# A change to a kernel

A Trainium2 kernel in raw Bass. Each change is traced through the code before it is run; then its result is given, and at the end why.

## The inputs

From the reference program:

~~~python
kernel_name = 'mk_adj_ffn_d1_adj_r2_5acef4'
~~~

The reference program's inputs, by name, type and shape:

~~~text
x: float32 [32, 256, 128]
adj: float32 [32, 256, 256]
L0_gnn_Wq: float32 [128, 128]
L0_gnn_Wk: float32 [128, 128]
L0_gnn_Wv: float32 [128, 128]
L0_gnn_Wo: float32 [128, 128]
L0_gnn_bo: float32 [128]
L0_ffn_Wg: float32 [8, 128]
L0_ffn_bg: float32 [8]
L0_ffn_W1: float32 [8, 512, 128]
L0_ffn_b1: float32 [8, 512]
L0_ffn_W2: float32 [8, 128, 512]
L0_ffn_b2: float32 [8, 128]
~~~

## The kernel

This version passes the check below. Parts that the changes do not touch are left out, as marked.

~~~python
from contextlib import ExitStack
import concourse.bass as bass
from concourse import mybir
P = 128
F32 = mybir.dt.float32
BF16 = mybir.dt.bfloat16
U32 = mybir.dt.uint32
I32 = mybir.dt.int32
ALU = mybir.AluOpType
ACT = mybir.ActivationFunctionType
AX = mybir.AxisListType
ds = bass.ds
HEADS = 8
SLOTS = 2
# ... lines 15 to 19 left out
DMA = 16
def wait_apart(eng, waited, sem, value):
    if isinstance(value, int):
        if value > 0:
            eng.wait_ge(sem, value)
        return
    eng.wait_ge(sem, value)
    eng.sem_inc(waited, 1)
class Chain:
    def __init__(self, eng, sem, waited):
        self.eng, self.sem, self.waited = eng, sem, waited
# ... lines 31 to 36 left out
        self.i, self.k = None, 0
    def value(self):
        return self.n + self.k if self.i is None else self.i * self.per + (self.n + self.k)
    def count(self, ins):
        ins.then_inc(self.sem, 1)
# ... lines 42 to 53 stand in the diff
    def __call__(self, t, i, u, off):
        if isinstance(t, int):
            i, u = (t + off) // 4, (t + off) % 4 - off
        if self.at is not i:
            at = self.table[0:1, i:i + 1] if isinstance(i, int) else self.table[0:1, ds(i, 1)]
            self.at, self.word = i, self.eng.value_load(at, min_val=0, max_val=2 ** 18 - 1)
        return (self.word >> (3 * (u + off + 1))) & 7
def adj_moe_kernel(nc, x, adj, Wq, Wk, Wv, Wo, bo, Wg, bg, W1, b1, W2, b2, out):
    NB, N, D = x.shape
    E, F, _ = W1.shape
    HD = D // HEADS
    NC = N // P
    NT = NB * NC
    T = NT * P
    FC = F // P
    HG = 4
    VW = P // HG
    GR = NC * HEADS // 2
    KS = len(Q_PARTS) * HD
    ROW = D + 2
    CAP = T + P
    NTILES = (SLOTS * T + E * (P - 1)) // P
    NTILES += -NTILES % 4
    SURPLUS = NTILES - SLOTS * T // P
# ... lines 78 to 81 left out
    xs = nc.dram_tensor("routed_rows", [E * CAP + SURPLUS * P, ROW], F32, kind="Internal").ap()
    ys = nc.dram_tensor("slot_results", [SLOTS * T + PADS * P, D], F32, kind="Internal").ap()
    parts_dram = nc.dram_tensor("qk_parts", [2, P, PARTS, 2 * N], BF16, kind="Internal").ap()
# ... lines 85 to 87 left out
    with ExitStack() as ctx:
        def sb(name, shape, dt=F32):
            return ctx.enter_context(nc.sbuf_tensor(name, shape, dt))
        def sem(name):
            return ctx.enter_context(nc.semaphore(name))
        psS = ctx.enter_context(nc.psum_tensor("psS", [P, 2, 512], F32))
        psT = ctx.enter_context(nc.psum_tensor("psT", [P, 2, 512], F32))
        psO = ctx.enter_context(nc.psum_tensor("psO", [P, 512], F32))
        psX = ctx.enter_context(nc.psum_tensor("psX", [P, 512], F32))
        psQ = ctx.enter_context(nc.psum_tensor("psQ", [P, 512], F32))
        psR = ctx.enter_context(nc.psum_tensor("psR", [P, 512], F32))
        ident = sb("ident", [P, P])
# ... lines 100 to 105 stand in the diff
        wT = sb("wT", [P, 4, P])
        wg_raw = sb("wg_raw", [E, D])
        wgT = sb("wgT", [P, E])
        bo_bc = sb("bo_bc", [P, D])
        bg_bc = sb("bg_bc", [P, E])
# ... lines 111 to 115 left out
        w2T = sb("w2T", [P, E * FC * D])
        xin = sb("xin", [P, 2, NC * D])
        adj_in = sb("adj_in", [P, 2, NC * N])
        x1 = sb("x1", [P, NT * D])
# ... lines 120 to 125 stand in the diff
        qk = sb("qk", [P, 2 * N])
        rest = sb("rest", [P, 2 * N])
        parts = sb("parts", [P, 2, PARTS, 2 * N], BF16)
        qp = sb("qp", [KS, 2, HEADS, N], BF16)
        kp = sb("kp", [KS, 2, HEADS, N], BF16)
        vaug = sb("vaug", [P, 2, NC, HEADS, VW])
        adjT = sb("adjT", [P, 2, NC, N])
        nmax = sb("nmax", [P, 4, 2])
# ... lines 134 to 136 left out
        rec = sb("rec", [P, 16])
        on = sb("on", [P, NC * D])
        onT = sb("onT", [P, NC * D])
        stats2 = sb("stats2", [P, NC, 6])
# ... lines 141 to 146 stand in the diff
        top = sb("top", [P, NC, 8])
        topi = sb("topi", [P, NC, 8], U32)
        topf = sb("topf", [P, NC, SLOTS])
        onehot = sb("onehot", [P, NC, SLOTS, E])
        member = sb("member", [P, NC, E], BF16)
        gap = sb("gap", [P, NC])
        egap = sb("egap", [P, NC])
        den2 = sb("den2", [P, NC])
        base = sb("base", [P, E])
        posn = sb("posn", [P, NC, E])
        possel = sb("possel", [P, NC, SLOTS, E])
        posf = sb("posf", [P, NC, SLOTS])
        posi = sb("posi", [P, 2, NC * SLOTS], U32)
        dest = sb("dest", [P, NC, SLOTS])
# ... lines 161 to 198 left out
        s_dc = sem("s_dc")
        s_xin = [sem(f"s_xin{p}") for p in range(2)]
# ... lines 201 to 203 left out
        s_ln = sem("s_ln")
        s_rstd = sem("s_rstd")
        s_xn = sem("s_xn")
        s_xb = sem("s_xb")
        s_xTp = sem("s_xTp")
        s_xT = sem("s_xT")
# ... lines 210 to 213 left out
        s_v = sem("s_v")
        s_ap = sem("s_ap")
        s_a = sem("s_a")
        s_s = sem("s_s")
# ... lines 218 to 223 left out
        s_otp = sem("s_otp")
        s_on = sem("s_on")
        s_ontp = sem("s_ontp")
        s_ont = sem("s_ont")
        s_y = sem("s_y")
        s_ln2 = sem("s_ln2")
        s_rstd2 = sem("s_rstd2")
        s_x2 = sem("s_x2")
        s_x2c = sem("s_x2c")
        s_x2tp = sem("s_x2tp")
        s_x2t = sem("s_x2t")
        s_gate = sem("s_gate")
# ... lines 236 to 241 stand in the diff
        s_padd = sem("s_padd")
        s_tab = sem("s_tab")
        s_ac = sem("s_ac")
        s_w1 = sem("s_w1")
# ... lines 246 to 263 left out
        def ge_apart(eng, s, v):
            wait_apart(eng, s_waited, s, v)
        def group_of(m):
            return m // (GR // NC), 2 * (m % (GR // NC))
        def has(v, off, count):
            return not isinstance(v, int) or 0 <= v + off < count
        def ge(eng, s, v):
            if not isinstance(v, int) or v > 0:
                eng.wait_ge(s, v)
        def pipeline(eng, body, lo, first, times, step, hi, chains=()):
            for v in range(lo, first):
                body(v, v // step, v % step)
            with eng.Fori(0, times) as it:
                for chain, per in chains:
                    chain.enter(it, per)
                i = it + first // step
                for u in range(step):
                    body(it * step + (first + u), i, u)
            for chain, _ in chains:
                chain.leave(times)
# ... lines 284 to 290 stand in the diff
            return i + (par + off) // 2, (par + off) % 2
        def batch_of(view, b):
            return view[b] if isinstance(b, int) else view[ds(b, 1)].rearrange("o p c d -> (o p) c d")
        def tile_span(t, n):
            return slice(t * D, (t + n) * D) if isinstance(t, int) else ds(t * D, n * D)
# ... lines 296 to 298 left out
        def _(sp):
# ... lines 300 to 302 left out
            sp.dma_start(bo_bc[:, :], bo.unsqueeze(0).broadcast_to([P, D])).then_inc(s_w, DMA)
            sp.dma_start(bg_bc[:, :], bg.unsqueeze(0).broadcast_to([P, E])).then_inc(s_w, DMA)
# ... lines 305 to 308 left out
            def body(b, i, par):
                if has(b, 4, NB):
                    _, q = use(i, par, 4)
                    ge_apart(sp, s_xn, b + 3)
                    ge(sp, s_xb, b + 3)
                    sp.dma_start(chunks(xin[:, q, :]), batch_of(x_v, b + 4)).then_inc(s_xin[q], DMA)
                if has(b, 2, NB):
# ... lines 316 to 324 left out
                    for k in range(len(Q_PARTS)):
                        rows_k = slice(HD * k, HD * (k + 1))
                        sp.dma_start(qp[rows_k, q], src[Q_PARTS[k], :, :, 0:N]).then_inc(s_pack[q], DMA)
                        sp.dma_start(kp[rows_k, q], src[K_PARTS[k], :, :, N:2 * N]).then_inc(s_pack[q], DMA)
                if isinstance(b, int) and b == 1:
                    for e in range(WR):
                        expert_matrices(e)
                    sp.dma_start(b1_bc[:, :], b1.rearrange("e f -> (e f)").unsqueeze(0)
                                 .broadcast_to([P, E * F])).then_inc(s_b, DMA)
                    sp.dma_start(b2_bc[:, :], b2.rearrange("e f -> (e f)").unsqueeze(0)
                                 .broadcast_to([P, E * D])).then_inc(s_b, DMA)
# ... lines 336 to 341 left out
            for p in range(2):
                sp.wait_ge(s_sc[p], DMA * NC * SLOTS * (NB // 2))
            def body(t, i, u):
                if has(t, 0, NTILES):
# ... lines 346 to 349 left out
                    sp.dma_start(xr[:, u, :], xs[ds(first_row, P)]).then_inc(f_in[u], DMA)
            tiles(sp, body)
            for p in range(4):
                sp.wait_ge(f_sc[p], DMA * (NTILES // 4))
            ys_v = ys[0:SLOTS * T].rearrange("(g c p s) d -> g p c (s d)", c=CG, p=P, s=SLOTS)
            def body(g, i, u):
                ge_apart(sp, c_sum, g - 1)
                sp.dma_start(yin[:, u], ys_v[g] if isinstance(g, int) else
                             ys_v[ds(g, 1)].rearrange("o p c d -> (o p) c d")).then_inc(c_in[u], DMA)
            pipeline(sp, body, 0, 2, NT // CG // 2 - 1, 2, NT // CG)
        @block.gpsimd
        def _(pool):
# ... lines 362 to 364 left out
            link(g.affine_select(out=ident[:, :], in_=ident[:, :], compare_op=ALU.is_equal, fill=0.0,
                                 base=0, pattern=[[-1, P]], channel_multiplier=1))
            link(g.memset(before[:, :], 1.0))
            link(g.affine_select(out=before[:, :], in_=before[:, :], compare_op=ALU.is_gt, fill=0.0,
# ... lines 369 to 374 stand in the diff
            link(g.iota(padrow[:, :, D:D + 1].rearrange("p e o -> p (e o)"), pattern=[[P, PADS]], base=SLOTS * T,
                        channel_multiplier=1, allow_small_or_imprecise_dtypes=True))
            for tile, pattern, mult in ((iota_e[:, :], [[1, E]], 0), (base[:, :], [[CAP, E]], 0),
                                        (ebase[:, :], [[CAP, E]], 0), (part_i[:, :], [[1, 1]], 1),
                                        (iota_t[:, :], [[1, NTILES]], 0),
                                        (dest[:, :, :], [[SLOTS * P, NC], [1, SLOTS]], SLOTS)):
                link(g.iota(tile, pattern=pattern, base=0, channel_multiplier=mult,
                            allow_small_or_imprecise_dtypes=True))
            pool.dma_start(xs[E * CAP:E * CAP + SURPLUS * P].rearrange("(k p) r -> p k r", p=P),
                           padrow[:, E:PADS, :]).then_inc(s_padd, DMA)
# ... lines 385 to 395 stand in the diff
                if has(b, 2, NB):
                    h, q = use(i, par, 2)
                    pool.wait_ge(s_qk, b + 3)
                    link.count(g.tensor_tensor(rest[:, :], qk[:, :], parts[:, q, 0, :], ALU.subtract))
                    link(g.tensor_tensor(parts[:, q, 1, :], qk[:, :], parts[:, q, 0, :], ALU.subtract))
                    g.tensor_tensor(parts[:, q, 2, :], rest[:, :], parts[:, q, 1, :],
                                    ALU.subtract).then_inc(s_parts, 1)
# ... lines 403 to 418 stand in the diff
                                     padrow[:, e, :], None).then_inc(s_padd, DMA)
            def body(t, i, u):
                if has(t, -1, NTILES):
                    v = (u - 1) % 4
                    ge_apart(pool, f_yw, t)
                    g.indirect_dma_start(ys, bass.IndirectOffsetOnAxis(ap=yi[:, v:v + 1], axis=0),
                                         yw[:, v, :], None).then_inc(f_sc[v], DMA)
            tiles(pool, body)
        @block.scalar
        def _(act):
            s = nc.scalar
            act.wait_ge(s_const, 1)
            def exps(b, m, G):
                act.wait_ge(s_max, G + 1)
                ge(act, s_t, G - 1)
                for j in range(2):
                    ins = s.activation(ex[:, m % 2, j * N:(j + 1) * N], psS[:, m % 2, j * N:(j + 1) * N],
                                       ACT.Exp, bias=nmax[:, m % 4, j:j + 1])
                ins.then_inc(s_exp, 1)
            def body(b, i, par):
                for m in range(GR):
                    if m + 2 < GR and has(b, 0, NB) or m + 2 >= GR and has(b, 1, NB):
                        exps(b, (m + 2) % GR, b * GR + (m + 2))
                    if m == 0 and has(b, -1, NB):
                        act.wait_ge(s_av, GR * b)
                        s.activation(o_sb[:, :], psO[:, :], ACT.Copy).then_inc(s_o, 1)
                    if m == 0 and has(b, 2, NB):
# ... lines 446 to 454 stand in the diff
                        ge(act, s_parts, b + 2)
                        s.activation(qk[:, :], psQ[:, :], ACT.Copy).then_inc(s_ac, 1)
                        ge(act, s_store[q], DMA * h)
                        s.activation(parts[:, q, 0, :], psQ[:, :], ACT.Copy).then_inc(s_qk, 1)
                    if m == 3 and has(b, 1, NB):
                        _, q = use(i, par, 1)
# ... lines 461 to 467 stand in the diff
                        s.activation(onT[:, :], psR[:, 0:N], ACT.Copy).then_inc(s_ont, 1)
                    if m == 4 and has(b, 1, NB):
                        _, q = use(i, par, 1)
                        act.wait_ge(s_ap, b + 2)
# ... lines 472 to 482 stand in the diff
                s.activation(w2T[:, e * FC * D:(e + 1) * FC * D], psT[:, e % 2, :], ACT.Copy).then_inc(s_w2, 1)
            def body(t, i, u):
                if has(t, 2, NTILES):
                    act.wait_ge(f_xp, t + 3)
                    ge(act, f_h, t + 1)
                    s.activation(xrT[:, u % 2, :], (psX, psO)[u % 2][:, 0:P], ACT.Copy).then_inc(f_xT, 1)
                if has(t, 0, NTILES):
                    act.wait_ge(f_hp, t + 1)
                    ge(act, f_y, t - 1)
                    s.activation(hT[:, u % 2, :], psT[:, u % 2, :], ACT.Relu).then_inc(f_hT, 1)
            tiles(act, body)
            def body(g, i, u):
                act.wait_ge(c_sum, g + 1)
                src = x1[:, tile_span(g * CG, CG)].rearrange("p (c d) -> p c d", c=CG)
                dst = out_v[:, g * CG:(g + 1) * CG, :] if isinstance(g, int) else out_v[:, ds(g * CG, CG), :]
                act.dma_start(dst, src).then_inc(c_out, DMA)
            pipeline(act, body, 0, 2, NT // CG // 2 - 1, 2, NT // CG)
            act.wait_ge(c_out, DMA * (NT // CG))
        @block.vector
        def _(dve):
            v = nc.vector
            link = Chain(dve, s_dc, s_waited)
            dve.wait_ge(s_wt, 1)
            v.tensor_scalar(wT[:, 0, :], psS[:, 0, 0:P], float(HD) ** -0.5, None, ALU.mult).then_inc(s_wts, 1)
            v.tensor_copy(wT[:, 1:4, :].rearrange("p k o -> p (k o)"), psS[:, 0, P:4 * P]).then_inc(s_wts, 1)
# ... lines 508 to 601 stand in the diff
                        ge(dve, s_av, G - 1)
                        v.tensor_tensor(pT[:, m % 2, :].rearrange("p (j c q) -> p j c q", j=2, c=NC),
# ... lines 604 to 624 stand in the diff
            link(v.tensor_scalar(cnt_i[:, :], ntile[:, :], float(P - 1), None, ALU.add))
            link(v.tensor_scalar(cnt_t[:, :], cnt_i[:, :], 7, None, ALU.arith_shift_right))
            link(v.tensor_copy(ntile[:, :], cnt_t[:, :]))
            link(v.tensor_copy(endt[:, :], ntile[:, :]))
            for e in range(1, E):
                link(v.tensor_tensor(endt[:, e:e + 1], endt[:, e:e + 1], endt[:, e - 1:e], ALU.add))
            link(v.tensor_tensor(past[:, :, :], iota_t[:, :].unsqueeze(2).broadcast_to([1, NTILES, E]),
                                 endt[0:1, :].unsqueeze(1).broadcast_to([1, NTILES, E]), ALU.is_ge))
            link(v.tensor_reduce(te[:, :], past[:, :, :], AX.X, ALU.add))
            link(v.tensor_tensor(pastw[:, :, :], past[:, :, :],
                                 ntile[0:1, :].unsqueeze(1).broadcast_to([1, NTILES, E]), ALU.mult))
            link(v.tensor_reduce(tw[:, :], pastw[:, :, :], AX.X, ALU.add))
            link(v.tensor_tensor(ta[:, :], iota_t[:, :], tw[:, :], ALU.subtract))
            link(v.memset(tep[:, :], 0.0))
            link(v.tensor_scalar(tep[:, 1:NTILES + 1], te[:, :], float(E - 1), None, ALU.min))
            link(v.memset(packf[:, :], 0.0))
            for k in range(6):
                link(v.scalar_tensor_tensor(out=packf[:, :], in0=tep[:, k:k + NTILES - 3:4], scalar=float(E ** k),
# ... lines 643 to 645 left out
            v.scalar_tensor_tensor(out=tab_row[:, :], in0=ta[:, :], scalar=float(P), in1=tb[:, :],
                                   op0=ALU.mult, op1=ALU.add).then_inc(s_tab, 1)
            for e in range(E):
                dve.wait_ge(s_wp, 2 * e + 1)
                v.tensor_copy(w1T[:, e * F:(e + 1) * F], psS[:, e % 2, :]).then_inc(s_w1, 1)
# ... lines 651 to 653 left out
            def body(t, i, u):
                if has(t, 1, NTILES):
# ... lines 656 to 659 left out
                    v.tensor_tensor(hb[:, w, :], psS[:, w, :], b1_bc[:, ds(e * F, F)], ALU.add).then_inc(f_hb, 1)
# ... lines 661 to 665 left out
                if has(t, -1, NTILES):
# ... lines 667 to 671 left out
                    v.tensor_scalar(yw[:, r, :], yb[:, w, :], yp[:, r:r + 1], None,
                                    ALU.mult).then_inc(f_yw, 1)
            tiles(dve, body, [(link, 8)])
            def body(g, i, u):
# ... lines 676 to 678 left out
                v.tensor_tensor(r, ysum[:, u].rearrange("p c d -> p (c d)"), r, ALU.add).then_inc(c_sum, 1)
            pipeline(dve, body, 0, 2, NT // CG // 2 - 1, 2, NT // CG, [(link, 2)])
        @block.tensor
        def _(pe):
            t_ = nc.tensor
# ... lines 684 to 687 left out
            t_.transpose(psX[:, 0:E], wg_raw[:, :], ident[0:E, 0:E]).then_inc(s_wt, 1)
            pe.wait_ge(s_wts, 3)
            def scores(b, i, par, off, m, G):
# ... lines 691 to 694 left out
                qc, h0 = group_of(m)
# ... lines 696 to 698 left out
                ins.then_inc(s_s, 1)
            def transposes(b, m):
                G = b * GR + m
                pe.wait_ge(s_exp, G + 1)
# ... lines 703 to 706 left out
            def values(b, q, m, G):
                if m == 0:
                    pe.wait_ge(s_v, b + 1)
                    ge(pe, s_o, b)
                pe.wait_ge(s_mul, G + 1)
                qc, h0 = group_of(m)
                col = (qc * (HEADS // HG) + h0 // HG) * P
                for j in range(2):
                    r = VW * ((h0 + j) % HG)
                    for c in range(NC):
                        ins = t_.matmul(psO[r:r + VW, col:col + P], vaug[:, q, c, h0 + j, :],
# ... lines 718 to 720 left out
            def body(b, i, par):
                for m in range(GR):
                    if has(b, 0, NB):
                        transposes(b, m)
                    if m + 2 < GR and has(b, 0, NB):
                        scores(b, i, par, 0, m + 2, b * GR + (m + 2))
                    if m + 2 >= GR and has(b, 1, NB):
                        scores(b, i, par, 1, m + 2 - GR, b * GR + (m + 2))
                    if m == 0 and has(b, -1, NB):
# ... lines 730 to 739 stand in the diff
                    if m == 1 and has(b, 2, NB):
# ... lines 741 to 774 stand in the diff
                        pe.wait_ge(s_on, b)
                        for c in range(NC):
                            ins = t_.transpose(psR[:, c * P:(c + 1) * P], on[:, c * D:(c + 1) * D], ident[:, :])
                        ins.then_inc(s_ontp, 1)
                    if m == 4 and has(b, 1, NB):
# ... lines 780 to 785 stand in the diff
                                                   adj_in[:, q, c0 * N + c * P:c0 * N + (c + 1) * P], ident[:, :])
                        ins.then_inc(s_ap, 1)
                    if m == 4 and has(b, -1, NB):
                        pe.wait_ge(s_ont, b)
                        for c in range(NC):
# ... lines 791 to 808 stand in the diff
                ge(pe, s_w1, e - 1)
                for c in range(FC):
                    ins = t_.transpose(psS[:, e % 2, c * P:(c + 1) * P], w1_raw[:, e % WR, c * D:(c + 1) * D], ident[:, :])
                ins.then_inc(s_wp, 1)
                ge(pe, s_w2, e - 1)
                for c in range(FC):
                    ins = t_.transpose(psT[:, e % 2, c * P:(c + 1) * P], w2_raw[:, e % WR, c * P:(c + 1) * P], ident[:, :])
# ... lines 816 to 820 left out
            def body(t, i, u):
                if has(t, 2, NTILES):
                    w, r = u % 2, (u + 2) % 4
                    pe.wait_ge(f_in[r], DMA * (i + (u + 2) // 4 + 1))
                    ge(pe, f_xT, t + 1)
                    t_.transpose((psX, psO)[w][:, 0:P], xr[:, r, 0:D], ident[:, :]).then_inc(f_xp, 1)
                if has(t, 1, NTILES):
# ... lines 828 to 831 left out
                    t_.matmul(psS[:, w, :], xrT[:, w, :], w1T[:, ds(e * F, F)], start=True, stop=True).then_inc(f_h, 1)
# ... lines 833 to 868 left out
~~~

## The check

Each version is built for the chip and then run in the instruction-level simulator with its race detector on. The run must end, and the outputs must be finite and agree with the reference within bounds. A version can fail by a data race, a semaphore race, a deadlock, NaN or inf, wrong values, a read of memory that it has not written, or a refusal by the build. The simulator fills memory that was never written with NaN and refuses most reads of bytes that still belong to an earlier tile.

## Change 1, to the kernel above

~~~diff
--- before.py
+++ after.py
@@ -42,12 +42,13 @@
         self.k += 1
         if self.i is None:
             self.n, self.k = self.n + 1, 0
+    def after(self):
+        self.eng.wait_ge(self.sem, self.value())
+    def after_apart(self):
+        wait_apart(self.eng, self.waited, self.sem, self.value())
     def __call__(self, ins):
         self.count(ins)
-        self.eng.wait_ge(self.sem, self.value())
-    def apart(self, ins):
-        self.count(ins)
-        wait_apart(self.eng, self.waited, self.sem, self.value())
+        self.after()
 class Experts:
     def __init__(self, eng, table):
         self.eng, self.table, self.at, self.word = eng, table, None, None
@@ -100,6 +101,7 @@
         before = sb("before", [P, P], BF16)
         ones_bf = sb("ones_bf", [P, P], BF16)
         neg_half = sb("neg_half", [P, 2])
+        minus1 = sb("minus1", [P, 2])
         adj_eps = sb("adj_eps", [P, 1])
         iota_e = sb("iota_e", [P, E])
         w_raw = sb("w_raw", [P, 4, P])
@@ -120,6 +122,7 @@
         stats = sb("stats", [P, NC, 6])
         mv = sb("mv", [P, 2, NC, 2])
         rstd = sb("rstd", [P, 2, NC])
+        shift = sb("shift", [P, 2, NC])
         var_e = sb("var_e", [P, NC])
         xn = sb("xn", [P, 2, NC * D])
         xT = sb("xT", [P, 2, N])
@@ -141,6 +144,7 @@
         mv2 = sb("mv2", [P, NC, 2])
         var2 = sb("var2", [P, NC])
         rstd2 = sb("rstd2", [P, NC])
+        shift2 = sb("shift2", [P, NC])
         rows = sb("rows", [P, 2, NC, SLOTS, ROW])
         x2T = sb("x2T", [P, N])
         gate = sb("gate", [P, NC, E])
@@ -236,6 +240,8 @@
         s_top = sem("s_top")
         s_gexp = sem("s_gexp")
         s_rank = sem("s_rank")
+        s_gin = sem("s_gin")
+        s_rin = sem("s_rin")
         s_pos = sem("s_pos")
         s_sc = [sem(f"s_sc{p}") for p in range(2)]
         s_pad = sem("s_pad")
@@ -284,7 +290,7 @@
             for v in range(first + step * times, hi):
                 body(v, v // step, v % step)
         def batches(eng, body, chains=()):
-            pipeline(eng, body, -4, 2, (NB - 6) // 2, 2, NB + 2, chains)
+            pipeline(eng, body, -4, 4, (NB - 8) // 2, 2, NB + 3, chains)
         def tiles(eng, body, chains=()):
             pipeline(eng, body, -2, 4, NTILES // 4 - 2, 4, NTILES + 1, chains)
         def use(i, par, off):
@@ -369,6 +375,7 @@
                                  base=0, pattern=[[1, P]], channel_multiplier=-1))
             link(g.memset(ones_bf[:, :], 1.0))
             link(g.memset(neg_half[:, :], -0.5))
+            link(g.memset(minus1[:, :], -1.0))
             link(g.memset(adj_eps[:, :], ADJ_EPS))
             link(g.memset(vaug[:, :, :, :, :], 1.0))
             link(g.memset(padrow[:, :, :], 0.0))
@@ -385,11 +392,21 @@
             pool.sem_inc(s_const, 1)
             pool.wait_ge(s_w, DMA * 7)
             def body(b, i, par):
+                if has(b, -3, NB):
+                    _, q = use(i, par, -3)
+                    ge_apart(pool, s_pos, b - 2)
+                    for c in range(NC):
+                        for s in range(SLOTS):
+                            k = c * SLOTS + s
+                            g.indirect_dma_start(xs, bass.IndirectOffsetOnAxis(ap=posi[:, q, k:k + 1], axis=0),
+                                                 rows[:, q, c, s, :], None).then_inc(s_sc[q], DMA)
                 if has(b, 3, NB):
                     h, q = use(i, par, 3)
                     ge_apart(pool, s_ln, b + 4)
                     link(g.tensor_scalar(var_e[:, :], mv[:, q, :, 1], LN_EPS, None, ALU.add))
-                    g.tensor_tensor(rstd[:, q, :], var_e[:, :], neg_half[:, :], ALU.pow).then_inc(s_rstd, 1)
+                    link(g.tensor_tensor(rstd[:, q, :], var_e[:, :], neg_half[:, :], ALU.pow))
+                    link(g.tensor_tensor(shift[:, q, :], mv[:, q, :, 0], rstd[:, q, :], ALU.mult))
+                    g.tensor_tensor(shift[:, q, :], shift[:, q, :], minus1[:, :], ALU.mult).then_inc(s_rstd, 1)
                     pool.wait_ge(s_xin[q], DMA * (h + 1))
                     g.tensor_tensor(chunks(x1[:, tile_span((b + 3) * NC, NC)]), chunks(xin[:, q, :]),
                                     bo_bc[:, :].unsqueeze(1).broadcast_to([P, NC, D]), ALU.add).then_inc(s_xb, 1)
@@ -403,16 +420,10 @@
                 if has(b, -1, NB):
                     ge_apart(pool, s_ln2, b)
                     link(g.tensor_scalar(var2[:, :], mv2[:, :, 1], LN_EPS, None, ALU.add))
-                    g.tensor_tensor(rstd2[:, :], var2[:, :], neg_half[:, :], ALU.pow).then_inc(s_rstd2, 1)
-                if has(b, -2, NB):
-                    _, q = use(i, par, -2)
-                    ge_apart(pool, s_pos, b - 1)
-                    for c in range(NC):
-                        for s in range(SLOTS):
-                            k = c * SLOTS + s
-                            g.indirect_dma_start(xs, bass.IndirectOffsetOnAxis(ap=posi[:, q, k:k + 1], axis=0),
-                                                 rows[:, q, c, s, :], None).then_inc(s_sc[q], DMA)
-            batches(pool, body, [(link, 8)])
+                    link(g.tensor_tensor(rstd2[:, :], var2[:, :], neg_half[:, :], ALU.pow))
+                    link(g.tensor_tensor(shift2[:, :], mv2[:, :, 0], rstd2[:, :], ALU.mult))
+                    g.tensor_tensor(shift2[:, :], shift2[:, :], minus1[:, :], ALU.mult).then_inc(s_rstd2, 1)
+            batches(pool, body, [(link, 16)])
             pool.wait_ge(s_pad, 1)
             for e in range(E):
                 g.indirect_dma_start(xs, bass.IndirectOffsetOnAxis(ap=padi[:, e:e + 1], axis=0),
@@ -446,9 +457,6 @@
                         _, q = use(i, par, 2)
                         act.wait_ge(s_xTp, b + 3)
                         s.activation(xT[:, q, :], psX[:, 0:N], ACT.Copy).then_inc(s_xT, 1)
-                    if m == 0 and has(b, -2, NB):
-                        act.wait_ge(s_top, b - 1)
-                        s.activation(egap[:, :], gap[:, :], ACT.Exp).then_inc(s_gexp, 1)
                     if m == 1 and has(b, 2, NB):
                         h, q = use(i, par, 2)
                         act.wait_ge(s_qkp, b + 3)
@@ -461,7 +469,7 @@
                         act.wait_ge(s_vp, b + 2)
                         ge(act, s_av, GR * b)
                         s.activation(vaug[:, q, :, :, 0:HD],
-                                     psX[:, N:2 * N].rearrange("p (c h d) -> p c h d", c=NC, h=HEADS),
+                                     psX[:, 0:N].rearrange("p (c h d) -> p c h d", c=NC, h=HEADS),
                                      ACT.Copy).then_inc(s_v, 1)
                     if m == 3 and has(b, -1, NB):
                         act.wait_ge(s_ontp, b)
@@ -472,11 +480,31 @@
                         ge(act, s_mul, GR * b)
                         s.activation(adjT[:, q, :, :], psQ[:, :].rearrange("p (c k) -> p c k", c=NC),
                                      ACT.Identity, bias=adj_eps[:, 0:1]).then_inc(s_a, 1)
+                    if m == 4 and has(b, -2, NB):
+                        act.wait_ge(s_top, b - 1)
+                        s.activation(egap[:, :], gap[:, :], ACT.Exp).then_inc(s_gexp, 1)
+                    if m == 5 and has(b, 3, NB):
+                        _, q = use(i, par, 3)
+                        act.wait_ge(s_rstd, b + 4)
+                        ge(act, s_xTp, b + 2)
+                        for c in range(NC):
+                            ins = s.activation(xn[:, q, c * D:(c + 1) * D], xin[:, q, c * D:(c + 1) * D], ACT.Identity,
+                                               bias=shift[:, q, c:c + 1], scale=rstd[:, q, c:c + 1])
+                        ins.then_inc(s_xn, 1)
                     if m == 6 and has(b, -1, NB):
+                        h, q = use(i, par, -1)
+                        act.wait_ge(s_rstd2, b)
+                        ge(act, s_sc[q], DMA * NC * SLOTS * h)
+                        for c in range(NC):
+                            ins = s.activation(rows[:, q, c, 0, 0:D], x1[:, tile_span((b - 1) * NC + c, 1)],
+                                               ACT.Identity, bias=shift2[:, c:c + 1], scale=rstd2[:, c:c + 1])
+                        ins.then_inc(s_x2, 1)
+                    if m == 7 and has(b, -1, NB):
                         _, q = use(i, par, -1)
+                        act.wait_ge(s_x2, b)
+                        s.activation(rows[:, q, :, 1, 0:D], rows[:, q, :, 0, 0:D], ACT.Copy).then_inc(s_x2c, 1)
                         act.wait_ge(s_x2tp, b)
                         s.activation(x2T[:, :], psR[:, 0:N], ACT.Copy).then_inc(s_x2t, 1)
-                        s.activation(rows[:, q, :, 1, 0:D], rows[:, q, :, 0, 0:D], ACT.Copy).then_inc(s_x2c, 1)
             batches(act, body)
             for e in range(E):
                 act.wait_ge(s_wp, 2 * e + 2)
@@ -508,94 +536,56 @@
             v.tensor_copy(wgT[:, :], psX[:, 0:E]).then_inc(s_wts, 1)
             dve.wait_ge(s_const, 1)
             dve.wait_ge(s_w, DMA * 7)
-            def first_norm_stats(b, i, par):
-                h, q = use(i, par, 3)
-                ge_apart(dve, s_xin[q], DMA * (h + 1))
-                for c in range(NC):
-                    link.apart(v.bn_stats(stats[:, c, :], xin[:, q, c * D:(c + 1) * D]))
-                for c in range(NC):
-                    ins = v.bn_aggr(mv[:, q, c, :], stats[:, c, :])
-                    if c < NC - 1:
-                        link.apart(ins)
-                ins.then_inc(s_ln, 1)
-            def first_norm(b, i, par):
-                _, q = use(i, par, 3)
-                dve.wait_ge(s_rstd, b + 4)
-                ge(dve, s_xTp, b + 2)
-                for c in range(NC):
-                    ins = v.tensor_scalar(xn[:, q, c * D:(c + 1) * D], xin[:, q, c * D:(c + 1) * D],
-                                          mv[:, q, c, 0:1], rstd[:, q, c:c + 1], ALU.subtract, ALU.mult)
-                ins.then_inc(s_xn, 1)
-            def normalise(b):
-                dve.wait_ge(s_otp, b)
-                o = psR[:, :].rearrange("p (k w) -> p k w", w=VW)
-                link(v.reciprocal(rec[:, :].unsqueeze(2), o[:, :, HD:HD + 1]))
-                v.tensor_tensor(on[:, :].rearrange("p (k d) -> p k d", d=HD), o[:, :, 0:HD],
-                                rec[:, :].unsqueeze(2).broadcast_to([P, 16, HD]), ALU.mult).then_inc(s_on, 1)
-            def second_norm_stats(b):
-                dve.wait_ge(s_y, b)
-                dve.wait_ge(s_xb, b)
-                r = x1[:, tile_span((b - 1) * NC, NC)]
-                link.apart(v.tensor_tensor(r, psR[:, N:2 * N], r, ALU.add))
-                for c in range(NC):
-                    link.apart(v.bn_stats(stats2[:, c, :], x1[:, tile_span((b - 1) * NC + c, 1)]))
-                for c in range(NC):
-                    ins = v.bn_aggr(mv2[:, c, :], stats2[:, c, :])
-                    if c < NC - 1:
-                        link.apart(ins)
-                ins.then_inc(s_ln2, 1)
-            def second_norm(b, i, par):
-                h, q = use(i, par, -1)
-                dve.wait_ge(s_rstd2, b)
-                ge(dve, s_sc[q], DMA * NC * SLOTS * h)
-                for c in range(NC):
-                    ins = v.tensor_scalar(rows[:, q, c, 0, 0:D], x1[:, tile_span((b - 1) * NC + c, 1)],
-                                          mv2[:, c, 0:1], rstd2[:, c:c + 1], ALU.subtract, ALU.mult)
-                ins.then_inc(s_x2, 1)
-            def top_two(b):
-                dve.wait_ge(s_gate, b)
-                link.apart(v.tensor_tensor(gate[:, :, :], psR[:, N:N + NC * E].rearrange("p (c e) -> p c e", c=NC),
-                                     bg_bc[:, :].unsqueeze(1).broadcast_to([P, NC, E]), ALU.add))
-                for c in range(NC):
-                    link.apart(v.max(top[:, c, :], gate[:, c, :]))
-                for c in range(NC):
-                    link.apart(v.max_index(topi[:, c, :], top[:, c, :], gate[:, c, :]))
-                link(v.tensor_copy(topf[:, :, :], topi[:, :, 0:SLOTS]))
-                link(v.tensor_tensor(onehot[:, :, :, :],
-                                     iota_e[:, :].unsqueeze(1).unsqueeze(1).broadcast_to([P, NC, SLOTS, E]),
-                                     topf[:, :, :].unsqueeze(3).broadcast_to([P, NC, SLOTS, E]), ALU.is_equal))
-                link(v.tensor_tensor(gap[:, :], top[:, :, 1], top[:, :, 0], ALU.subtract))
-                v.tensor_tensor(member[:, :, :], onehot[:, :, 0, :], onehot[:, :, 1, :],
-                                ALU.add).then_inc(s_top, 1)
-            def places(b, i, par):
-                _, q = use(i, par, -2)
-                dve.wait_ge(s_gexp, b - 1)
-                link(v.tensor_scalar(den2[:, :], egap[:, :], 1.0, None, ALU.add))
-                link(v.reciprocal(rows[:, q, :, 0, D + 1:D + 2], den2[:, :].unsqueeze(2)))
-                link(v.tensor_tensor(rows[:, q, :, 1, D + 1:D + 2], rows[:, q, :, 0, D + 1:D + 2],
-                                     egap[:, :].unsqueeze(2), ALU.mult))
-                link(v.tensor_copy(rows[:, q, :, :, D:D + 1], dest[:, :, :].unsqueeze(3)))
-                link(v.tensor_scalar(dest[:, :, :], dest[:, :, :], float(SLOTS * N), None, ALU.add))
-                dve.wait_ge(s_rank, b - 1)
-                o = N + 32
-                link(v.tensor_tensor(posn[:, :, :], psR[:, o:o + NC * E].rearrange("p (c e) -> p c e", c=NC),
-                                     base[:, :].unsqueeze(1).broadcast_to([P, NC, E]), ALU.add))
-                link(v.tensor_tensor(base[:, :], psR[:, o + NC * E:o + NC * E + E], base[:, :], ALU.add))
-                link(v.tensor_tensor(possel[:, :, :, :], onehot[:, :, :, :],
-                                     posn[:, :, :].unsqueeze(2).broadcast_to([P, NC, SLOTS, E]), ALU.mult))
-                link(v.tensor_reduce(posf[:, :, :], possel[:, :, :, :], AX.X, ALU.add))
-                dve.wait_ge(s_x2c, b - 1)
-                v.tensor_copy(posi[:, q, :], posf[:, :, :].rearrange("p c s -> p (c s)")).then_inc(s_pos, 1)
             def body(b, i, par):
                 for m in range(GR):
+                    last, tail, front = has(b, -2, NB), has(b, -1, NB), has(b, 3, NB)
+                    _, q2 = use(i, par, -2)
+                    h3, q3 = use(i, par, 3)
+                    G = b * GR + m
                     if m + 2 < GR and has(b, 0, NB) or m + 2 >= GR and has(b, 1, NB):
-                        m2 = (m + 2) % GR
-                        dve.wait_ge(s_s, b * GR + (m + 3))
-                        v.tensor_reduce(nmax[:, m2 % 4, :], psS[:, m % 2, :].rearrange("p (j k) -> p j k", j=2),
+                        dve.wait_ge(s_s, G + 3)
+                        v.tensor_reduce(nmax[:, (m + 2) % 4, :], psS[:, m % 2, :].rearrange("p (j k) -> p j k", j=2),
                                         AX.X, ALU.max, negate=True).then_inc(s_max, 1)
+                    if m == 0 and front:
+                        ge_apart(dve, s_ln, b + 3)
+                        ge_apart(dve, s_xin[q3], DMA * (h3 + 1))
+                        for c in range(NC):
+                            link.count(v.bn_stats(stats[:, c, :], xin[:, q3, c * D:(c + 1) * D]))
+                    if m == 1 and last:
+                        link.after_apart()
+                        ge_apart(dve, s_gin, b - 1)
+                        for c in range(NC):
+                            link.count(v.max(top[:, c, :], gate[:, c, :]))
+                    if m == 2 and last:
+                        link.after()
+                        link.count(v.tensor_copy(topf[:, :, :], topi[:, :, 0:SLOTS]))
+                    if m == 3 and last:
+                        link.after()
+                        v.tensor_tensor(member[:, :, :], onehot[:, :, 0, :], onehot[:, :, 1, :],
+                                        ALU.add).then_inc(s_top, 1)
+                    if m == 3 and tail:
+                        if not last:
+                            link.after()
+                        v.tensor_tensor(on[:, :].rearrange("p (k d) -> p k d", d=HD),
+                                        psR[:, :].rearrange("p (k w) -> p k w", w=VW)[:, :, 0:HD],
+                                        rec[:, :].unsqueeze(2).broadcast_to([P, 16, HD]), ALU.mult).then_inc(s_on, 1)
+                    if m == 5 and tail:
+                        link.after_apart()
+                        for c in range(NC):
+                            link.count(v.bn_stats(stats2[:, c, :], x1[:, tile_span((b - 1) * NC + c, 1)]))
+                    if m == 6 and last:
+                        link.after()
+                        v.tensor_tensor(base[:, :], psX[:, NC * E:(NC + 1) * E], base[:, :], ALU.add).then_inc(s_rin, 1)
+                        dve.wait_ge(s_gexp, b - 1)
+                        link.count(v.tensor_scalar(den2[:, :], egap[:, :], 1.0, None, ALU.add))
+                        link.count(v.tensor_copy(rows[:, q2, :, :, D:D + 1], dest[:, :, :].unsqueeze(3)))
+                    if m == 7 and last:
+                        link.after()
+                        link.count(v.tensor_reduce(posf[:, :, :], possel[:, :, :, :], AX.X, ALU.add))
+                        link.count(v.tensor_tensor(rows[:, q2, :, 1, D + 1:D + 2], rows[:, q2, :, 0, D + 1:D + 2],
+                                                   egap[:, :].unsqueeze(2), ALU.mult))
                     if has(b, 0, NB):
-                        qc, _ = m // 4, 0
-                        G = b * GR + m
+                        qc, _ = group_of(m)
                         if m == 0:
                             dve.wait_ge(s_a, b + 1)
                         dve.wait_ge(s_t, G + 1)
@@ -604,21 +594,60 @@
                                         psT[:, m % 2, :].rearrange("p (j c q) -> p j c q", j=2, c=NC),
                                         adjT[:, par, :, qc * P:(qc + 1) * P].unsqueeze(1)
                                         .broadcast_to([P, 2, NC, P]), ALU.mult).then_inc(s_mul, 1)
-                    if m == 0 and has(b, 3, NB):
-                        first_norm_stats(b, i, par)
-                    if m == 1 and has(b, -2, NB):
-                        places(b, i, par)
-                    if m == 2 and has(b, -1, NB):
-                        normalise(b)
-                    if m == 2 and has(b, 3, NB):
-                        first_norm(b, i, par)
-                    if m == 4 and has(b, -1, NB):
-                        second_norm_stats(b)
-                    if m == 5 and has(b, -1, NB):
-                        second_norm(b, i, par)
-                    if m == 7 and has(b, -1, NB):
-                        top_two(b)
-            batches(dve, body, [(link, 2 * 25)])
+                    if m == 0 and last:
+                        dve.wait_ge(s_gate, b - 1)
+                        v.tensor_tensor(gate[:, :, :], psQ[:, 0:NC * E].rearrange("p (c e) -> p c e", c=NC),
+                                        bg_bc[:, :].unsqueeze(1).broadcast_to([P, NC, E]), ALU.add).then_inc(s_gin, 1)
+                    if m == 0 and front:
+                        link.after_apart()
+                        for c in range(NC):
+                            ins = v.bn_aggr(mv[:, q3, c, :], stats[:, c, :])
+                            if c < NC - 1:
+                                link.count(ins)
+                        ins.then_inc(s_ln, 1)
+                    if m == 1 and last:
+                        link.after_apart()
+                        for c in range(NC):
+                            link.count(v.max_index(topi[:, c, :], top[:, c, :], gate[:, c, :]))
+                    if m == 2 and last:
+                        link.after()
+                        link.count(v.tensor_tensor(
+                            onehot[:, :, :, :], iota_e[:, :].unsqueeze(1).unsqueeze(1).broadcast_to([P, NC, SLOTS, E]),
+                            topf[:, :, :].unsqueeze(3).broadcast_to([P, NC, SLOTS, E]), ALU.is_equal))
+                        link.count(v.tensor_tensor(gap[:, :], top[:, :, 1], top[:, :, 0], ALU.subtract))
+                    if m == 2 and tail:
+                        dve.wait_ge(s_otp, b)
+                        link.count(v.reciprocal(rec[:, :].unsqueeze(2),
+                                                psR[:, :].rearrange("p (k w) -> p k w", w=VW)[:, :, HD:HD + 1]))
+                    if m == 4 and tail:
+                        dve.wait_ge(s_y, b)
+                        dve.wait_ge(s_xb, b)
+                        x1_b = x1[:, tile_span((b - 1) * NC, NC)]
+                        link.count(v.tensor_tensor(x1_b, psR[:, N:2 * N], x1_b, ALU.add))
+                    if m == 5 and tail:
+                        link.after_apart()
+                        for c in range(NC):
+                            ins = v.bn_aggr(mv2[:, c, :], stats2[:, c, :])
+                            if c < NC - 1:
+                                link.count(ins)
+                        ins.then_inc(s_ln2, 1)
+                    if m == 5 and last:
+                        dve.wait_ge(s_rank, b - 1)
+                        ge(dve, s_rin, b - 2)
+                        link.count(v.tensor_tensor(posn[:, :, :], psX[:, 0:NC * E].rearrange("p (c e) -> p c e", c=NC),
+                                                   base[:, :].unsqueeze(1).broadcast_to([P, NC, E]), ALU.add))
+                    if m == 6 and last:
+                        link.after()
+                        link.count(v.tensor_tensor(possel[:, :, :, :], onehot[:, :, :, :],
+                                                   posn[:, :, :].unsqueeze(2).broadcast_to([P, NC, SLOTS, E]), ALU.mult))
+                        link.count(v.reciprocal(rows[:, q2, :, 0, D + 1:D + 2], den2[:, :].unsqueeze(2)))
+                        link.count(v.tensor_scalar(dest[:, :, :], dest[:, :, :], float(SLOTS * N), None, ALU.add))
+                    if m == 7 and last:
+                        link.after()
+                        dve.wait_ge(s_x2c, b - 1)
+                        v.tensor_copy(posi[:, q2, :], posf[:, :, :].rearrange("p c s -> p (c s)")).then_inc(s_pos, 1)
+            batches(dve, body, [(link, 2 * 23)])
+            dve.wait_ge(s_rin, NB)
             link(v.tensor_scalar(padf[:, :], base[:, :], part_i[:, 0:1], None, ALU.add))
             v.tensor_copy(padi[:, :], padf[:, :]).then_inc(s_pad, 1)
             link(v.tensor_tensor(ntile[:, :], base[:, :], ebase[:, :], ALU.subtract))
@@ -730,10 +759,19 @@
                         values(b - 1, (par + 1) % 2, GR - 1, b * GR - 1)
                     if m > 0 and has(b, 0, NB):
                         values(b, par, m - 1, b * GR + (m - 1))
+                    if m == 0 and has(b, -2, NB):
+                        pe.wait_ge(s_x2t, b - 1)
+                        if has(b, 1, NB):
+                            pe.wait_ge(s_a, b + 1)
+                        for c in range(NC):
+                            ins = t_.matmul(psQ[:, c * E:(c + 1) * E], x2T[:, c * P:(c + 1) * P],
+                                            wgT[:, :], start=True, stop=True)
+                        ins.then_inc(s_gate, 1)
                     if m == 0 and has(b, 2, NB):
                         _, q = use(i, par, 2)
                         pe.wait_ge(s_xn, b + 3)
-                        ge(pe, s_xT, b + 2)
+                        ge(pe, s_v, b + 1)
+                        ge(pe, s_rin, b - 2)
                         for c in range(NC):
                             ins = t_.transpose(psX[:, c * P:(c + 1) * P], xn[:, q, c * D:(c + 1) * D], ident[:, :])
                         ins.then_inc(s_xTp, 1)
@@ -741,34 +779,21 @@
                         _, q = use(i, par, 2)
                         pe.wait_ge(s_xT, b + 3)
                         ge(pe, s_a, b + 1)
+                        ge(pe, s_gin, b - 1)
                         for k in range(2):
                             ins = t_.matmul(psQ[:, k * N:(k + 1) * N], wT[:, k, :], xT[:, q, :], start=True, stop=True)
                         ins.then_inc(s_qkp, 1)
-                    if m == 1 and has(b, -2, NB):
-                        pe.wait_ge(s_top, b - 1)
-                        o = N + 32
-                        for c in range(NC):
-                            t_.matmul(psR[:, o + c * E:o + (c + 1) * E], before[:, :], member[:, c, :],
-                                      start=True, stop=(c == 0))
-                            for c0 in range(c):
-                                t_.matmul(psR[:, o + c * E:o + (c + 1) * E], ones_bf[:, :], member[:, c0, :],
-                                          start=False, stop=(c0 == c - 1))
-                        for c in range(NC):
-                            ins = t_.matmul(psR[:, o + NC * E:o + NC * E + E], ones_bf[:, :], member[:, c, :],
-                                            start=(c == 0), stop=(c == NC - 1))
-                        ins.then_inc(s_rank, 1)
                     if m == 2 and has(b, -1, NB):
                         pe.wait_ge(s_o, b)
-                        ge(pe, s_pos, b - 1)
+                        ge(pe, s_x2t, b - 1)
                         for k in range(4):
                             ins = t_.transpose(psR[:, k * P:(k + 1) * P], o_sb[:, k * P:(k + 1) * P], ident[:, :])
                         ins.then_inc(s_otp, 1)
                     if m == 3 and has(b, 1, NB):
                         _, q = use(i, par, 1)
-                        ge(pe, s_v, b + 1)
-                        pe.wait_ge(s_xT, b + 2)
-                        for c in range(NC):
-                            ins = t_.matmul(psX[:, N + c * P:N + (c + 1) * P], xT[:, q, c * P:(c + 1) * P],
+                        pe.wait_ge(s_xT, b + 3 if has(b, 2, NB) else b + 2)
+                        for c in range(NC):
+                            ins = t_.matmul(psX[:, c * P:(c + 1) * P], xT[:, q, c * P:(c + 1) * P],
                                             wT[:, 2, :], start=True, stop=True)
                         ins.then_inc(s_vp, 1)
                     if m == 3 and has(b, -1, NB):
@@ -780,6 +805,7 @@
                         h, q = use(i, par, 1)
                         pe.wait_ge(s_adjin[q], DMA * (h + 1))
                         ge(pe, s_qk, b + 3 if has(b, 2, NB) else b + 2)
+                        ge(pe, s_gin, b - 1)
                         for c in range(NC):
                             for c0 in range(NC):
                                 ins = t_.transpose(psQ[:, c * N + c0 * P:c * N + (c0 + 1) * P],
@@ -791,18 +817,26 @@
                             ins = t_.matmul(psR[:, N + c * P:N + (c + 1) * P], onT[:, c * P:(c + 1) * P],
                                             wT[:, 3, :], start=True, stop=True)
                         ins.then_inc(s_y, 1)
-                    if m == 6 and has(b, -1, NB):
+                    if m == 5 and has(b, -2, NB):
+                        pe.wait_ge(s_top, b - 1)
+                        if has(b, 1, NB):
+                            pe.wait_ge(s_v, b + 2)
+                        for c in range(NC):
+                            t_.matmul(psX[:, c * E:(c + 1) * E], before[:, :], member[:, c, :],
+                                      start=True, stop=(c == 0))
+                            for c0 in range(c):
+                                t_.matmul(psX[:, c * E:(c + 1) * E], ones_bf[:, :], member[:, c0, :],
+                                          start=False, stop=(c0 == c - 1))
+                        for c in range(NC):
+                            ins = t_.matmul(psX[:, NC * E:(NC + 1) * E], ones_bf[:, :], member[:, c, :],
+                                            start=(c == 0), stop=(c == NC - 1))
+                        ins.then_inc(s_rank, 1)
+                    if m == 7 and has(b, -1, NB):
                         _, q = use(i, par, -1)
                         pe.wait_ge(s_x2, b)
                         for c in range(NC):
                             ins = t_.transpose(psR[:, c * P:(c + 1) * P], rows[:, q, c, 0, 0:D], ident[:, :])
                         ins.then_inc(s_x2tp, 1)
-                    if m == 7 and has(b, -1, NB):
-                        pe.wait_ge(s_x2t, b)
-                        for c in range(NC):
-                            ins = t_.matmul(psR[:, N + c * E:N + (c + 1) * E], x2T[:, c * P:(c + 1) * P],
-                                            wgT[:, :], start=True, stop=True)
-                        ins.then_inc(s_gate, 1)
             batches(pe, body)
             for e in range(E):
                 pe.wait_ge(s_wl[e % WR], DMA * 2 * (e // WR + 1))
~~~

### Trace

1. The diff, in order.
- Chain: `after`, `after_apart` split from `__call__`; `apart` removed.
- New SBUF `minus1`, `shift`, `shift2`; new semaphores `s_gin`, `s_rin`.
- `batches`: first 2→4, trips (NB-6)//2→(NB-8)//2, end NB+2→NB+3.
- Pool: scatter moves to lag 3, at the body's head; `shift`, `shift2` computed; chain period 8→16.
- ACT: takes `xn` (m=5) and `rows` normalisation (m=6); `x2c` to m=7, `egap` to m=4; V read from `psX[:, 0:N]`.
- DVE: body re-staged, period 2*25→2*23, `s_rin` wait at the end.
- PE: gate to `psQ` at m=0, rank to `psX` at m=5, V to `psX[:, 0:N]`, x2 transpose to m=7.

2. Loop range. Static b runs -4..3, the loop 4..NB-5, then static to NB+2. `has` is true for symbolic b, so every stage must be live at 4..NB-5: offset -3 needs b≥3, offset +4 needs b≤NB-5. Both hold. The last scatter, batch NB-1, falls at b=NB+2, inside the range.

3. Chain periods, with NC=2 and GR=8. DVE per batch: bn_stats 2, bn_aggr 1, max 2, max_index 2, topf 1, onehot and gap 2, rec 1, x1 1, bn_stats2 2, bn_aggr 1, posn 1, den2 and dest copy 2, possel, reciprocal and dest add 3, posf and weight 2. The sum is 23, matching `2 * 23`. Pool: var_e, rstd, shift, rest, parts1, var2, rstd2, shift2 make 8, matching 16.

4. Does each DVE consumer follow its producer's wait? topf follows max_index through m=2's `after`; member follows onehot and gap through m=3's. At b=1 `last` is false, and `if not last: link.after()` covers rec. At m=6 the first `after` covers posn, so `base` is written after posn read it; the second covers den2 and the dest copy. At m=7 the weight product follows the reciprocal, and posi follows posf and the weight through the second `after`. Calls to bn_stats, bn_aggr, max and max_index keep the apart form. The next posn read of `base` waits `ge(dve, s_rin, b - 2)`, the previous iteration's count.

5. psX. The removed `ge(pe, s_xT, b + 2)` raises a question: at b=-1 the transpose of batch 1 waits s_v 0 and s_rin -3, both skipped, while ACT may still read batch 0. PE at b=-2, m=1 waited `s_xT, b + 3` = 1, so that read is done. Steady state: transpose at m=0 waits s_v b+1 and s_rin b-2; V at m=3 waits s_xT b+3; rank at m=5 waits s_v b+2; DVE's reads end with s_rin.

6. psX at b=NB-2: `has(b, 2)` is false, so V writes with no s_rin wait. PE earlier ran `values(b, 0)`, waiting s_mul from DVE iteration NB-2, m=0, which comes after the base read at m=6 of NB-3. The Trainium skill calls the VectorE queue strict FIFO, and posn and earlier counted operations were waited for as well. Later ranks wait s_top b-1, which follows the previous iteration's base add on DVE.

7. psQ. Gate at b waits s_a b+1 (the previous adjacency copy). qk waits s_gin b-1, and so does the adjacency transpose. At b=NB-1 the s_a wait is dropped; the previous adjacency read was ACT at NB-2, m=4, and gate waits s_x2t NB-2, raised by ACT at m=7 of that same iteration, later in ACT's FIFO. At b=NB the earlier gate read sits behind PE's s_mul waits; at NB+1 behind `s_on` of iteration NB.

8. psR. o transposes wait s_x2t b-1; onT waits s_on; y waits s_ont; the x2 transpose waits s_x2, which follows s_rstd2, s_ln2 and hence the x1 add that read `psR[:, N:2N]`. No two engines meet in that bank.

9. New buffers. `minus1` is memset under `link` before s_const. `shift` is written after rstd under `link`, negated in place, then s_rstd rises; ACT waits `s_rstd, b + 4`. Could mv, rstd or shift be overwritten while batch b+1 (same slot) is read? DVE writes mv for b+3 only after s_xin for b+3, whose load waited s_xn b+2, that is, ACT finished batch b+1 and so pool had. Example b=-1: batch 2 waits s_xin[0] at 32, loaded after s_xn 1. Closed. For mv2 and shift2, DVE at m=5 has passed s_gate b-1, which goes back through x2t and x2 to s_rstd2. The arithmetic rstd*x + (-mean*rstd) equals the old form; the Trainium skill gives ACTIVATE per-partition scale and bias pointers.

10. rows and posi. ACT at m=6 waits s_sc[q] at 64*h with h=(b-1)//2, exactly the scatters of that parity through batch b-3, issued at the head of pool's iteration b. Pool there waits s_pos b-2, raised at DVE b-1, m=7, so no cycle. DVE's writes to the other slot come after s_gate, which lies behind ACT's s_sc wait for batch b-4. posi waits s_x2c b-1, so a scatter sees both copies of the row. `x2c` reads after `s_x2`, its same-engine wait.

11. Deadlock, iteration b. DVE m=0 gives s_ln; pool gives s_rstd; ACT m=5 uses it. PE m=0 needs s_xn b+3, from ACT b-1, m=5. DVE m=0 needs gate, placed on PE before anything needing DVE's m=0 gate result. DVE m=3 raises s_top, then ACT egap at m=4 and PE rank at m=5; DVE waits s_rank after its m=5 mul, whose s_t PE raised earlier. DVE m=5 raises s_ln2 before that wait; pool, past s_qk from ACT m=1, gives s_rstd2 to ACT m=6, then PE m=7, then ACT m=7. Everything points forward. SP's load of batch 2 at b=-2 needs s_xn 1, from ACT b=-3, available. Some SP lines are left out, and no verdict rests on them.

12. End. s_rin rises at b=2..NB+1, NB times, meeting `dve.wait_ge(s_rin, NB)` before `base` is read. x2T is read by gate at m=0 and rewritten only after PE's m=7 transpose. SBUF growth is tens of bytes per partition.

13. No fault remains. The riskiest new access is the shared psX region, where rank, V and the xn transposes now overlap; the s_v, s_xT and s_rin waits close it, with `ge(pe, s_rin, b - 2)` the key line and s_mul or s_top at the tail. The forecast is a pass, with residual risk in the left-out lines.

Verdict before the run: it passes the check (chance of passing: 85 in 100).

### Result

The version passed the check.

## Why change 1 passed

A near version failed with a data race:

~~~text
RaceCondition: Single-core race (core 0)
READ(gate) without proper synchronization with prior op WRITE(gate) which is DVE instruction #1309, but this READ is only synchronized with DVE instructions through #1305.
Prior Instruction I-2863 : DVE TensorTensor wait:S[s_gate]>=28 out=[dt.float32@gate_set:[[16, 128], [1, 16]]] in=[dt.float32@psQ_set:[[512, 128], [1, 16]], dt.float32@bg_bc_set:[[8, 128], [0, 2], [1, 8]]] op=AluOpType.add  update:S[s_gin]++1
Current Instruction I-2867 : DVE Max wait:S[s_dc]>=641 out=[dt.float32@top_set:[[16, 128], [1, 8]]] in=[dt.float32@gate_set:[[16, 128], [1, 8]]]  update:S[s_dc]++1
~~~

From that version to this one:

~~~diff
--- before.py
+++ after.py
@@ -554,4 +554,5 @@
                     if m == 1 and last:
                         link.after_apart()
+                        ge_apart(dve, s_gin, b - 1)
                         for c in range(NC):
                             link.count(v.max(top[:, c, :], gate[:, c, :]))
~~~

The place that could most easily have broken is a same-engine read after write. At m=0 the vector engine writes `gate[:, :, :]` and ends with `.then_inc(s_gin, 1)`, so that add does not raise the chain semaphore `s_dc`. At m=1 `v.max(top[:, c, :], gate[:, c, :])` reads it. `link.after_apart()` waits on `s_dc` only; `ge_apart(dve, s_gin, b - 1)` covers the add.

The near version lacks that line. Its message shows the add with `S[s_gate]>=28`, hence b=29, updating `s_gin`, and the Max waiting only `S[s_dc]>=641`. With 3 counts per front, 5 per tail and 15 per `last` stage, 32·3 + 28·5 + 27·15 = 641, every count before b=29's max. That fits NB=32 and a front that ended at b=28. In earlier iterations the counted `bn_aggr` followed the add, so likely the chain wait covered it; at b=29 nothing counted follows it. At b=29 `s_gin` has been raised for b=2..29, 28 times, equal to b-1.

The deciding rule is the message's, with the code. The Trainium skill's VectorE page agrees: a pipeline drain does not make a same-engine read after write safe.

On a chip. No chip run of this version is shown, and a pass in the simulator leaves that open.

The trace in hindsight. Step 3's 23 recounts, and its items, when grouped into front, tail and last stages, also yield the message's 641. Step 4 is the step nearest the risk, but it lists the consumers of chain-counted producers and passes over `gate`, whose producer raises `s_gin`; its "keep the apart form" says nothing of that. Step 7 uses `s_gin` only for PE's reuse of `psQ`. So the line that mattered went unexamined, and step 13 named `psX` as the riskiest access. The pass settles the psX, psQ and psR orderings in the simulator only. Step 11 says that no verdict rests on the left-out SP lines.

To carry over. When an operation in a chained vector sequence raises its own semaphore instead of the chain's, check that each same-engine reader of its result is covered, by a wait on that semaphore, for a later operation of that engine such as a chain-counted one, or on what follows from either, or by an explicit drain, and try the tail iterations where later counted operations have dropped out.
